# Projection phase: normalisation and bf16 splitting of the activations shared between the Vector, Scalar and GpSimd engines, with the first weight splits and loads moved earlier

A Trainium2 kernel in raw Bass, reviewed for correctness before it was run.

## The reference

~~~python
import numpy as np
import jax
import jax.numpy as jnp
def _softmax(x, axis=-1):
    return jax.nn.softmax(x, axis=axis)
def _gelu(x):
    return jax.nn.gelu(x, approximate=True)
def _silu(x):
    return jax.nn.silu(x)
def _sigmoid(x):
    return jax.nn.sigmoid(x)
def _layernorm(x, axis=-1, eps=1e-05):
    m = jnp.mean(x, axis=axis, keepdims=True)
    v = jnp.var(x, axis=axis, keepdims=True)
    return (x - m) / jnp.sqrt(v + eps)
def _scatter_add(tgt, idx, src, axis=0):
    return tgt.at[idx].add(src)
def _segment_sum(src, seg, n):
    return jax.ops.segment_sum(src, seg, n)
kernel_name = 'mk_conv_preact_d2_conv_nchw8_r2_1a1ac5'
def setup_inputs(seed: int=0):
    np.random.seed(seed)
    _w = jnp.asarray
    def _rec_inputs():
        import jax
        import jax.numpy as jnp
        _gk = jax.random.key(seed)
        x = 7.22e-05 + 1 * jax.random.normal(jax.random.fold_in(_gk, 1), (2, 8, 256, 512), jnp.float32)
        return x
    x = _rec_inputs()
    def _L0_conv_setup():
        import jax, jax.numpy as jnp
        import numpy as np
        import math
        B, C, F, W = (2, 8, 256, 512)
        HEADS = 8
        def _mcl(x, Wm, b):
            return jnp.einsum('bcgw,cfg->bcfw', x, Wm) + b[None, :, :, None]
        def _conv(x, w, b, pad):
            y = jax.lax.conv_general_dilated(x, w, window_strides=(1, 1), padding=[(0, 0), (pad, pad)], dimension_numbers=('NCHW', 'OIHW', 'NCHW'))
            return y + b[None, :, None, None]
        def _rope(t):
            d = t.shape[-1]
            seq = t.shape[-2]
            inv_freq = 1.0 / 10000.0 ** (jnp.arange(0, d, 2, dtype=jnp.float32) / d)
            freqs = jnp.arange(seq, dtype=jnp.float32)[:, None] * inv_freq[None, :]
            emb = jnp.repeat(freqs, 2, axis=-1)
            cos, sin = (jnp.cos(emb), jnp.sin(emb))
            tp = t.reshape(t.shape[:-1] + (d // 2, 2))
            rot = jnp.stack([-tp[..., 1], tp[..., 0]], axis=-1).reshape(t.shape)
            return t * cos.astype(t.dtype) + rot * sin.astype(t.dtype)
        key = jax.random.key(seed)
        ks = jax.random.split(key, 18)
        s = 0.02
        d = {'x': jax.random.normal(ks[0], (B, C, F, W), dtype=jnp.float32)}
        names = ['q', 'k', 'v', 'o']
        for i, n in enumerate(names):
            d['W' + n] = jax.random.normal(ks[1 + 4 * i], (C, F, F), dtype=jnp.float32) * s
            d['b' + n] = jnp.zeros((C, F), dtype=jnp.float32)
            kw = 7 if n != 'o' else 1
            d[n + '_conv_w'] = jax.random.normal(ks[2 + 4 * i], (C, C, 1, kw), dtype=jnp.float32) * s
            d[n + '_conv_b'] = jnp.zeros((C,), dtype=jnp.float32)
        return d
    _L0_conv_all = _L0_conv_setup()
    _L0_conv_in = {k: v for k, v in _L0_conv_all.items() if k in ('Wq', 'bq', 'q_conv_w', 'q_conv_b', 'Wk', 'bk', 'k_conv_w', 'k_conv_b', 'Wv', 'bv', 'v_conv_w', 'v_conv_b', 'Wo', 'bo', 'o_conv_w', 'o_conv_b')}
    del _L0_conv_all
    def _L1_conv_setup():
        import jax, jax.numpy as jnp
        import numpy as np
        PI = np.float32(np.pi)
        def compute_maps(height, width, ky, kx, stride=1, dilation=1):
            az = jnp.linspace(-1.0 + 1.0 / width, 1.0 - 1.0 / width, width, dtype=jnp.float32) * PI
            po = jnp.linspace(1.0 / (2 * height), 1.0 - 1.0 / (2 * height), height, dtype=jnp.float32) * PI
            azimuth, polar = jnp.meshgrid(az[::stride], po[::stride], indexing='xy')
            h, w = azimuth.shape
            sin_a, cos_a = (jnp.sin(azimuth), jnp.cos(azimuth))
            sin_p, cos_p = (jnp.sin(polar), jnp.cos(polar))
            axis_z = jnp.stack([sin_p * sin_a, -cos_p, sin_p * cos_a], axis=-1)
            axis_x = jnp.stack([cos_a, jnp.zeros_like(azimuth), -sin_a], axis=-1)
            axis_y = jnp.stack([cos_p * sin_a, sin_p, cos_p * cos_a], axis=-1)
            xv = jnp.arange(kx, dtype=jnp.float32) - kx // 2
            yv = jnp.arange(ky, dtype=jnp.float32) - ky // 2
            xx, yy = jnp.meshgrid(xv, yv, indexing='xy')
            scale = jnp.float32(dilation) * PI / height
            xyz = axis_z[:, :, None, None, :] + axis_x[:, :, None, None, :] * (xx * scale)[None, None, :, :, None] + axis_y[:, :, None, None, :] * (yy * scale)[None, None, :, :, None]
            xyz = xyz.reshape(h, w, ky * kx, 3)
            polar_s = jnp.arctan2(jnp.sqrt(xyz[..., 0] ** 2 + xyz[..., 2] ** 2), -xyz[..., 1])
            azim_s = jnp.arctan2(xyz[..., 0], xyz[..., 2])
            x_coords = (azim_s + PI) / (2 * PI) * width - 0.5
            y_coords = polar_s / PI * height - 0.5
            return (x_coords, y_coords)
        def bilinear_sample(x, gx, gy):
            B, C, H, W = x.shape
            x0f = jnp.floor(gx)
            y0f = jnp.floor(gy)
            wx = gx - x0f
            wy = gy - y0f
            x0 = x0f.astype(jnp.int32)
            y0 = y0f.astype(jnp.int32)
            x1 = x0 + 1
            y1 = y0 + 1
            x0 = jnp.mod(x0, W)
            x1 = jnp.mod(x1, W)
            y0 = jnp.clip(y0, 0, H - 1)
            y1 = jnp.clip(y1, 0, H - 1)
            xf = x.reshape(B, C, H * W)
            def gather(yi, xi):
                idx = (yi * W + xi).reshape(-1)
                return xf[:, :, idx].reshape(B, C, *yi.shape)
            v = gather(y0, x0) * ((1 - wx) * (1 - wy)) + gather(y0, x1) * (wx * (1 - wy)) + gather(y1, x0) * ((1 - wx) * wy) + gather(y1, x1) * (wx * wy)
            return v
        key = jax.random.key(seed)
        k1, k2, k3 = jax.random.split(key, 3)
        B, C, H, W = (2, 8, 256, 512)
        out_c, ky, kx = (8, 3, 3)
        x = jax.random.normal(k1, (B, C, H, W), dtype=jnp.float32)
        weight = jax.random.normal(k2, (out_c, C, ky, kx), dtype=jnp.float32) * 0.1
        bias = jax.random.normal(k3, (out_c,), dtype=jnp.float32) * 0.05
        return {'x': x, 'weight': weight, 'bias': bias}
    _L1_conv_all = _L1_conv_setup()
    _L1_conv_in = {k: v for k, v in _L1_conv_all.items() if k in ('weight', 'bias')}
    del _L1_conv_all
    return {'x': x, 'L0_conv_Wq': _L0_conv_in['Wq'], 'L0_conv_bq': _L0_conv_in['bq'], 'L0_conv_q_conv_w': _L0_conv_in['q_conv_w'], 'L0_conv_q_conv_b': _L0_conv_in['q_conv_b'], 'L0_conv_Wk': _L0_conv_in['Wk'], 'L0_conv_bk': _L0_conv_in['bk'], 'L0_conv_k_conv_w': _L0_conv_in['k_conv_w'], 'L0_conv_k_conv_b': _L0_conv_in['k_conv_b'], 'L0_conv_Wv': _L0_conv_in['Wv'], 'L0_conv_bv': _L0_conv_in['bv'], 'L0_conv_v_conv_w': _L0_conv_in['v_conv_w'], 'L0_conv_v_conv_b': _L0_conv_in['v_conv_b'], 'L0_conv_Wo': _L0_conv_in['Wo'], 'L0_conv_bo': _L0_conv_in['bo'], 'L0_conv_o_conv_w': _L0_conv_in['o_conv_w'], 'L0_conv_o_conv_b': _L0_conv_in['o_conv_b'], 'L1_conv_weight': _L1_conv_in['weight'], 'L1_conv_bias': _L1_conv_in['bias']}
def reference(x, L0_conv_Wq, L0_conv_bq, L0_conv_q_conv_w, L0_conv_q_conv_b, L0_conv_Wk, L0_conv_bk, L0_conv_k_conv_w, L0_conv_k_conv_b, L0_conv_Wv, L0_conv_bv, L0_conv_v_conv_w, L0_conv_v_conv_b, L0_conv_Wo, L0_conv_bo, L0_conv_o_conv_w, L0_conv_o_conv_b, L1_conv_weight, L1_conv_bias):
    import jax
    import jax.numpy as jnp
    def _L0_conv_ref(x, Wq, bq, q_conv_w, q_conv_b, Wk, bk, k_conv_w, k_conv_b, Wv, bv, v_conv_w, v_conv_b, Wo, bo, o_conv_w, o_conv_b):
        import jax, jax.numpy as jnp
        import numpy as np
        import math
        B, C, F, W = (2, 8, 256, 512)
        HEADS = 8
        def _mcl(x, Wm, b):
            return jnp.einsum('bcgw,cfg->bcfw', x, Wm) + b[None, :, :, None]
        def _conv(x, w, b, pad):
            y = jax.lax.conv_general_dilated(x, w, window_strides=(1, 1), padding=[(0, 0), (pad, pad)], dimension_numbers=('NCHW', 'OIHW', 'NCHW'))
            return y + b[None, :, None, None]
        def _rope(t):
            d = t.shape[-1]
            seq = t.shape[-2]
            inv_freq = 1.0 / 10000.0 ** (jnp.arange(0, d, 2, dtype=jnp.float32) / d)
            freqs = jnp.arange(seq, dtype=jnp.float32)[:, None] * inv_freq[None, :]
            emb = jnp.repeat(freqs, 2, axis=-1)
            cos, sin = (jnp.cos(emb), jnp.sin(emb))
            tp = t.reshape(t.shape[:-1] + (d // 2, 2))
            rot = jnp.stack([-tp[..., 1], tp[..., 0]], axis=-1).reshape(t.shape)
            return t * cos.astype(t.dtype) + rot * sin.astype(t.dtype)
        b, c, h, w = x.shape
        dh = h // HEADS
        def split_heads(y):
            return y.transpose(0, 1, 3, 2).reshape(b, c, w, HEADS, dh).transpose(0, 1, 3, 2, 4)
        q = _rope(split_heads(_conv(_mcl(x, Wq, bq), q_conv_w, q_conv_b, 3)))
        k = _rope(split_heads(_conv(_mcl(x, Wk, bk), k_conv_w, k_conv_b, 3)))
        v = split_heads(_conv(_mcl(x, Wv, bv), v_conv_w, v_conv_b, 3))
        qk = jnp.einsum('bceqd,bcekd->bceqk', q.astype(jnp.float32), k.astype(jnp.float32)) / math.sqrt(h)
        a = jax.nn.softmax(qk, axis=-1)
        o = jnp.einsum('bceqk,bcekd->bceqd', a, v.astype(jnp.float32))
        o = o.transpose(0, 1, 3, 2, 4).reshape(b, c, w, h).transpose(0, 1, 3, 2)
        return _conv(_mcl(o, Wo, bo), o_conv_w, o_conv_b, 0)
    def _L1_conv_ref(x, weight, bias):
        import jax, jax.numpy as jnp
        import numpy as np
        PI = np.float32(np.pi)
        def compute_maps(height, width, ky, kx, stride=1, dilation=1):
            az = jnp.linspace(-1.0 + 1.0 / width, 1.0 - 1.0 / width, width, dtype=jnp.float32) * PI
            po = jnp.linspace(1.0 / (2 * height), 1.0 - 1.0 / (2 * height), height, dtype=jnp.float32) * PI
            azimuth, polar = jnp.meshgrid(az[::stride], po[::stride], indexing='xy')
            h, w = azimuth.shape
            sin_a, cos_a = (jnp.sin(azimuth), jnp.cos(azimuth))
            sin_p, cos_p = (jnp.sin(polar), jnp.cos(polar))
            axis_z = jnp.stack([sin_p * sin_a, -cos_p, sin_p * cos_a], axis=-1)
            axis_x = jnp.stack([cos_a, jnp.zeros_like(azimuth), -sin_a], axis=-1)
            axis_y = jnp.stack([cos_p * sin_a, sin_p, cos_p * cos_a], axis=-1)
            xv = jnp.arange(kx, dtype=jnp.float32) - kx // 2
            yv = jnp.arange(ky, dtype=jnp.float32) - ky // 2
            xx, yy = jnp.meshgrid(xv, yv, indexing='xy')
            scale = jnp.float32(dilation) * PI / height
            xyz = axis_z[:, :, None, None, :] + axis_x[:, :, None, None, :] * (xx * scale)[None, None, :, :, None] + axis_y[:, :, None, None, :] * (yy * scale)[None, None, :, :, None]
            xyz = xyz.reshape(h, w, ky * kx, 3)
            polar_s = jnp.arctan2(jnp.sqrt(xyz[..., 0] ** 2 + xyz[..., 2] ** 2), -xyz[..., 1])
            azim_s = jnp.arctan2(xyz[..., 0], xyz[..., 2])
            x_coords = (azim_s + PI) / (2 * PI) * width - 0.5
            y_coords = polar_s / PI * height - 0.5
            return (x_coords, y_coords)
        def bilinear_sample(x, gx, gy):
            B, C, H, W = x.shape
            x0f = jnp.floor(gx)
            y0f = jnp.floor(gy)
            wx = gx - x0f
            wy = gy - y0f
            x0 = x0f.astype(jnp.int32)
            y0 = y0f.astype(jnp.int32)
            x1 = x0 + 1
            y1 = y0 + 1
            x0 = jnp.mod(x0, W)
            x1 = jnp.mod(x1, W)
            y0 = jnp.clip(y0, 0, H - 1)
            y1 = jnp.clip(y1, 0, H - 1)
            xf = x.reshape(B, C, H * W)
            def gather(yi, xi):
                idx = (yi * W + xi).reshape(-1)
                return xf[:, :, idx].reshape(B, C, *yi.shape)
            v = gather(y0, x0) * ((1 - wx) * (1 - wy)) + gather(y0, x1) * (wx * (1 - wy)) + gather(y1, x0) * ((1 - wx) * wy) + gather(y1, x1) * (wx * wy)
            return v
        out_c, in_c, ky, kx = weight.shape
        H, W = (x.shape[-2], x.shape[-1])
        gx, gy = compute_maps(H, W, ky, kx, stride=1, dilation=1)
        v = bilinear_sample(x, gx, gy)
        w = weight.reshape(out_c, in_c, ky * kx)
        y = jnp.einsum('bchwk,ock->bohw', v, w) + bias[None, :, None, None]
        return y
    def _gn(v, G=4, eps=1e-05):
        B_, C_, H_, W_ = v.shape
        g = v.reshape(B_, G, C_ // G, H_, W_)
        m = jnp.mean(g, axis=(2, 3, 4), keepdims=True)
        s = jnp.var(g, axis=(2, 3, 4), keepdims=True)
        return ((g - m) / jnp.sqrt(s + eps)).reshape(v.shape)
    def _ln_c(v, eps=1e-06):
        m = jnp.mean(v, axis=1, keepdims=True)
        s = jnp.var(v, axis=1, keepdims=True)
        return (v - m) / jnp.sqrt(s + eps)
    def _ln_t(v, eps=1e-05):
        m = jnp.mean(v, axis=-1, keepdims=True)
        s = jnp.var(v, axis=-1, keepdims=True)
        return (v - m) / jnp.sqrt(s + eps)
    def _to_tokens(v):
        B_, C_, H_, W_ = v.shape
        return v.reshape(B_, C_, H_ * W_).transpose(0, 2, 1)
    def _from_tokens(t, like):
        B_, C_, H_, W_ = like.shape
        return t.transpose(0, 2, 1).reshape(B_, C_, H_, W_)
    x = x + _L0_conv_ref(_gn(x), L0_conv_Wq, L0_conv_bq, L0_conv_q_conv_w, L0_conv_q_conv_b, L0_conv_Wk, L0_conv_bk, L0_conv_k_conv_w, L0_conv_k_conv_b, L0_conv_Wv, L0_conv_bv, L0_conv_v_conv_w, L0_conv_v_conv_b, L0_conv_Wo, L0_conv_bo, L0_conv_o_conv_w, L0_conv_o_conv_b)
    x = x + _L1_conv_ref(_gn(x), L1_conv_weight, L1_conv_bias)
    return x
_drawn_inputs = setup_inputs
def setup_inputs(seed=0):
    import zlib
    import numpy as np
    out = dict(_drawn_inputs(seed))
    spreads = {'L0_conv_bq': (0.0, 0.8),
     'L0_conv_q_conv_b': (0.0, 0.8),
     'L0_conv_bk': (0.0, 0.8),
     'L0_conv_k_conv_b': (0.0, 0.8),
     'L0_conv_bv': (0.0, 0.8),
     'L0_conv_v_conv_b': (0.0, 0.8),
     'L0_conv_bo': (0.0, 0.8),
     'L0_conv_o_conv_b': (0.0, 0.1)}
    factors = {'L0_conv_Wq': 8.0,
     'L0_conv_q_conv_w': 8.0,
     'L0_conv_Wk': 8.0,
     'L0_conv_k_conv_w': 8.0,
     'L0_conv_Wv': 8.0,
     'L0_conv_v_conv_w': 8.0,
     'L0_conv_Wo': 8.0,
     'L0_conv_o_conv_w': 8.0,
     'L1_conv_bias': 3.633}
    for name, (base, spread) in spreads.items():
        noise = np.random.default_rng([zlib.crc32(name.encode()), seed]).standard_normal(out[name].shape)
        drawn = base * np.exp(spread * noise) if base else spread * noise
        out[name] = jnp.asarray(drawn.astype(out[name].dtype))
    for name, factor in factors.items():
        out[name] = (out[name] * factor).astype(out[name].dtype)
    return out
~~~

## The kernel before

This version passed the check below.

Parts that the change does not touch are left out, as marked.

~~~python
import math
from contextlib import ExitStack
import numpy as np
import concourse.bass as bass
from concourse import mybir
FP32 = mybir.dt.float32
BF16 = mybir.dt.bfloat16
ALU = mybir.AluOpType
ACT = mybir.ActivationFunctionType
AX = mybir.AxisListType
B, C, F, W = 2, 8, 256, 512
P = 128
HEADS = 8
DH = F // HEADS
GROUPS = 4
CPG = C // GROUPS
FH = F // P
QKV = 3 * F
TAPS = 7
PAD = TAPS // 2
KW = P // C
OW = KW - TAPS + 1
WINDOWS = -(-W // OW)
WPAD = WINDOWS * OW
YROWS = WPAD + 2 * PAD
KR = P // C
OR = KR - 3
BLOCKS = -(-F // OR)
# ... lines 29 to 85 left out
SPHERE_WINDOWS, SPHERE_POLAR, SPHERE_SIDE, SPHERE_CENTRE = sphere_plan()
ENTRIES = SPHERE_SIDE.shape[1] // OR
CHUNK = 32
CHUNKS = -(-ENTRIES // CHUNK)
SPHERE_SIDE, SPHERE_CENTRE = (np.pad(a, ((0, 0), (0, (CHUNKS * CHUNK - ENTRIES) * OR))) for a in (SPHERE_SIDE, SPHERE_CENTRE))
# ... lines 91 to 99 left out
SPHERE_RUNS = sphere_runs()
NEAR = max(abs(s) for blk in SPHERE_WINDOWS for s in blk[3])
POLAR_SLOTS = [(s, r) for blk in SPHERE_POLAR for t in blk[2] for s, r in t]
PAD_L = -min(s for s, _ in POLAR_SLOTS)
PAD_R = max(s for s, _ in POLAR_SLOTS) + 1
TOP = max(r for _, r in POLAR_SLOTS if r < F // 2) + 1
BOTTOM = F - min(r for _, r in POLAR_SLOTS if r >= F // 2)
def rope_tables():
# ... lines 108 to 114 left out
    for t in (cos, sin):
        t = np.tile(np.stack([t * scale, t], 1), (P // DH, 1, 1)).reshape(P, 2, 1, 2, WPAD // 2)
# ... lines 117 to 131 left out
def allocators(nc, ctx):
    def sb(name, shape, dt=FP32):
        return ctx.enter_context(nc.sbuf_tensor(name, shape, dt))
    def ps(name, shape):
        return ctx.enter_context(nc.psum_tensor(name, shape, FP32))
    def sem(name):
        return ctx.enter_context(nc.semaphore(name))
    return sb, ps, sem
def used(n):
    return not isinstance(n, int) or n > 0
def primed(engine, sems, n):
    for s in sems:
        engine.sem_inc(s, n)
def project(nc, T, Y, band, qk_bias, v_bias):
    with ExitStack() as ctx:
        sb, ps, sem = allocators(nc, ctx)
        GT = CPG * FH
        x = sb("p_x", [P, B * C * FH, W])
        xh = sb("p_xh", [P, B * C * FH, W], BF16)
        xl = sb("p_xl", [P, B * C * FH, W], BF16)
        stats = sb("p_stats", [P, B * GROUPS, GT * 6])
        mv = sb("p_mv", [P, B * GROUPS, 2])
        mean = sb("p_mean", [P, B * GROUPS])
        dev = sb("p_dev", [P, B * GROUPS])
        dev2 = sb("p_dev2", [P, B * GROUPS])
        var = sb("p_var", [P, B * GROUPS])
        vare = sb("p_vare", [P, B * GROUPS])
        std = sb("p_std", [P, B * GROUPS])
        rstd = sb("p_rstd", [P, B * GROUPS])
        shift = sb("p_shift", [P, B * GROUPS])
        ones = sb("p_ones", [P, P])
        zero = sb("p_zero", [2 * PAD * C, QKV])
        w = [sb(f"p_w{s}", [P, FH, QKV]) for s in range(2)]
        wh = [sb(f"p_wh{s}", [P, FH, QKV], BF16) for s in range(2)]
        wl = [sb(f"p_wl{s}", [P, FH, QKV], BF16) for s in range(2)]
        bias = [sb(f"p_bias{s}", [P, 2, QKV // 2]) for s in range(2)]
        WT = W // P
        y = [sb(f"p_y{s}", [P, 2, QKV // 2]) for s in range(WT)]
        acc = [ps(f"p_acc{s}", [P, 2, 512]) for s in range(WT)]
        x_in = [sem(f"p_x_in{k}") for k in range(B * GROUPS)]
        w_in = [sem(f"p_w_in{s}") for s in range(2)]
        bias_in = [sem(f"p_bias_in{s}") for s in range(2)]
        w_split = sem("p_w_split")
        wh_done = sem("p_wh_done")
        ones_set = sem("p_ones_set")
        zero_set = sem("p_zero_set")
        zero_out = sem("p_zero_out")
        band_in = sem("p_band_in")
        tile_stats = sem("p_tile_stats")
        group_stats = sem("p_group_stats")
        stat_sums = sem("p_stat_sums")
        dve = sem("p_dve")
        std_ready = sem("p_std_ready")
        normed = sem("p_normed")
        x_hi = sem("p_x_hi")
        x_lo = sem("p_x_lo")
        acc_full = [sem(f"p_acc_full{s}") for s in range(2)]
        y_ready = [sem(f"p_y_ready{s}") for s in range(WT)]
        y_out = [sem(f"p_y_out{s}") for s in range(WT)]
        ORDER = [(b, g) for g in range(GROUPS) for b in range(B)]
        block = ctx.enter_context(nc.Block())
        @block.sync
        def _(sp):
            primed(sp, y_out, 1)
            for k, (b, g) in enumerate(ORDER):
                t0 = (b * C + g * CPG) * FH
                sp.dma_start(x[:, t0:t0 + GT, :],
                             T["x"][b, g * CPG:(g + 1) * CPG].rearrange("c (f p) w -> p (c f) w", p=P)).then_inc(x_in[k], 16)
            sp.wait_ge(zero_set, 1)
            for b in range(B):
                sp.dma_start(Y[b, 0:PAD].rearrange("w c f -> (w c) f"), zero[0:PAD * C]).then_inc(zero_out, 16)
                for r0 in range(PAD + W, YROWS, 2 * PAD):
                    n = min(2 * PAD, YROWS - r0)
                    sp.dma_start(Y[b, r0:r0 + n].rearrange("w c f -> (w c) f"), zero[0:n * C]).then_inc(zero_out, 16)
            for w in range(KW):
                sp.dma_start(band[w * C:(w + 1) * C].rearrange("c k (o w) -> c (k o) w", w=OW),
                             T["taps"][:, :, KW - 1 - w:KW - 1 - w + OW]).then_inc(band_in, 16)
            for kf in range(2 * FH):
                sp.dma_start(qk_bias[:, kf, :],
                             T["qkv_conv_b"][kf // FH:kf // FH + 1].broadcast_to([P, C])).then_inc(band_in, 16)
            sp.dma_start(v_bias[:],
                         T["qkv_conv_b"][2].rearrange("(o w a) -> o w a", w=1, a=1).broadcast_to([C, OW, 1])).then_inc(band_in, 16)
            with sp.Fori(0, C // 2) as i:
                for cc in range(2):
                    for b in range(B):
                        for t in range(WT):
                            sp.wait_ge(y_ready[t], 1 + (i * 2 + cc) * B + b + 1)
                            sp.dma_start(Y[b, PAD + t * P:PAD + (t + 1) * P, bass.ds(i * 2 + cc, 1)].rearrange("w a f -> w (a f)"),
                                         y[t][:].rearrange("p a n -> p (a n)")).then_inc(y_out[t], 16)
            for t in range(WT):
                sp.wait_ge(y_out[t], 1 + 16 * B * C)
            sp.wait_ge(band_in, 16 * (KW + 2 * FH + 1))
            sp.wait_ge(zero_out, 16 * B * (1 + len(range(PAD + W, YROWS, 2 * PAD))))
        @block.scalar
        def _(act):
            for cc in range(2):
                act.dma_start(w[cc][:], T["w_qkv"][cc].rearrange("(h p) n -> p h n", p=P)).then_inc(w_in[cc], 16)
                act.dma_start(bias[cc][:], T["b_qkv"][cc:cc + 1].rearrange("a (h n) -> a h n", h=2)
                              .broadcast_to([P, 2, QKV // 2])).then_inc(bias_in[cc], 16)
            act.wait_ge(dve, 3)
            nc.scalar.activation(std[:], vare[:], ACT.Sqrt).then_inc(std_ready, 1)
            for k, (b, g) in enumerate(ORDER):
                t0 = (b * C + g * CPG) * FH
                act.wait_ge(normed, k + 1)
                nc.scalar.activation(xh[:, t0:t0 + GT, :], x[:, t0:t0 + GT, :], ACT.Copy).then_inc(x_hi, 1)
            def high_part(i, cc):
                act.wait_ge(w_in[cc], 16 * (i + 1))
                act.wait_ge(acc_full[cc], 1 + i * B * WT)
                nc.scalar.activation(wh[cc][:], w[cc][:], ACT.Copy).then_inc(wh_done, 1)
            for cc in range(2):
                high_part(0, cc)
            with act.Fori(1, C // 2) as i:
                for cc in range(2):
                    act.wait_ge(w_split, 2 * i + cc - 1)
                    act.dma_start(w[cc][:], T["w_qkv"][bass.ds(2 * i + cc, 1)].rearrange("a (h p) n -> p (a h) n", p=P)).then_inc(w_in[cc], 16)
                    act.wait_ge(y_ready[WT - 1], 1 + B * (2 * i + cc - 1))
                    act.dma_start(bias[cc][:], T["b_qkv"][bass.ds(2 * i + cc, 1)].rearrange("a (h n) -> a h n", h=2)
                                  .broadcast_to([P, 2, QKV // 2])).then_inc(bias_in[cc], 16)
                    high_part(i, cc)
        @block.gpsimd
        def _(pool):
            nc.gpsimd.memset(ones[:], 1.0 / P).then_inc(ones_set, 1)
            nc.gpsimd.memset(zero[:], 0.0).then_inc(zero_set, 1)
            with pool.Fori(0, C // 2) as i:
                for cc in range(2):
                    pool.wait_ge(wh_done, 2 * i + cc + 1)
                    nc.gpsimd.tensor_tensor(wl[cc][:], w[cc][:], wh[cc][:], ALU.subtract).then_inc(w_split, 1)
        @block.vector
        def _(v):
            primed(v, y_ready, 1)
            for k, (b, g) in enumerate(ORDER):
                t0 = (b * C + g * CPG) * FH
                v.wait_ge(x_in[k], 16)
                for t in range(GT):
                    nc.vector.bn_stats(stats[:, b * GROUPS + g, 6 * t:6 * t + 6], x[:, t0 + t, :]).then_inc(tile_stats, 1)
            v.wait_ge(tile_stats, B * GROUPS * GT)
            for k in range(B * GROUPS):
                nc.vector.bn_aggr(mv[:, k, :], stats[:, k, :]).then_inc(group_stats, 1)
            v.wait_ge(stat_sums, 1)
            nc.vector.tensor_copy(mean[:], acc[WT - 1][:, 0, 0:B * GROUPS]).then_inc(dve, 1)
            nc.vector.tensor_tensor(dev[:], mv[:, :, 0], acc[WT - 1][:, 0, 0:B * GROUPS], ALU.subtract).then_inc(group_stats, 1)
            v.wait_ge(group_stats, B * GROUPS + 1)
            nc.vector.tensor_tensor(dev2[:], dev[:], dev[:], ALU.mult).then_inc(group_stats, 1)
            v.wait_ge(stat_sums, 2)
            nc.vector.tensor_copy(var[:], acc[WT - 1][:, 0, B * GROUPS:2 * B * GROUPS]).then_inc(dve, 1)
            v.wait_ge(dve, 2)
            nc.vector.tensor_scalar(vare[:], var[:], 1e-5, None, ALU.add).then_inc(dve, 1)
            v.wait_ge(std_ready, 1)
            nc.vector.reciprocal(rstd[:], std[:]).then_inc(dve, 1)
            v.wait_ge(dve, 4)
            nc.vector.scalar_tensor_tensor(shift[:], mean[:], -1.0, rstd[:], ALU.mult, ALU.mult).then_inc(dve, 1)
            v.wait_ge(dve, 5)
            def low_part(k):
                b, g = ORDER[k]
                t0 = (b * C + g * CPG) * FH
                v.wait_ge(x_hi, k + 1)
                nc.vector.tensor_tensor(xl[:, t0:t0 + GT, :], x[:, t0:t0 + GT, :], xh[:, t0:t0 + GT, :], ALU.subtract).then_inc(x_lo, 1)
            for k, (b, g) in enumerate(ORDER):
                t0, kg = (b * C + g * CPG) * FH, b * GROUPS + g
                nc.vector.tensor_scalar(x[:, t0:t0 + GT, :], x[:, t0:t0 + GT, :], rstd[:, kg:kg + 1], shift[:, kg:kg + 1],
                                        ALU.mult, ALU.add).then_inc(normed, 1)
                if k:
                    low_part(k - 1)
            low_part(len(ORDER) - 1)
            with v.Fori(0, C // 2) as i:
                for cc in range(2):
                    v.wait_ge(bias_in[cc], 16 * (i + 1))
                    for b in range(B):
                        for t in range(WT):
                            n = (i * 2 + cc) * B + b
                            v.wait_ge(acc_full[cc], 1 + (i * B + b) * WT + t + 1)
                            v.wait_ge(y_out[t], 1 + 16 * n)
                            nc.vector.tensor_tensor(y[t][:], acc[t][:, :, 0:QKV // 2], bias[cc][:], ALU.add).then_inc(y_ready[t], 1)
        @block.tensor
        def _(pe):
            primed(pe, acc_full, 1)
            pe.wait_ge(ones_set, 1)
            pe.wait_ge(group_stats, B * GROUPS)
            nc.tensor.matmul(acc[WT - 1][:, 0, 0:B * GROUPS], ones[:], mv[:, :, 0], start=True, stop=True)
            nc.tensor.matmul(acc[WT - 1][:, 0, B * GROUPS:2 * B * GROUPS], ones[:], mv[:, :, 1], start=True, stop=False).then_inc(stat_sums, 1)
            pe.wait_ge(group_stats, B * GROUPS + 2)
            nc.tensor.matmul(acc[WT - 1][:, 0, B * GROUPS:2 * B * GROUPS], ones[:], dev2[:], start=False, stop=True).then_inc(stat_sums, 1)
            with pe.Fori(0, C // 2) as i:
                for cc in range(2):
                    pe.wait_ge(w_split, 2 * i + cc + 1)
                    for b in range(B):
                        pe.wait_ge(x_lo, i * 2 + b + 1)
                        for t in range(WT):
                            n = (i * 2 + cc) * B + b
                            pe.wait_ge(y_ready[t], 1 + n)
                            for half in range(2):
                                cols = slice(half * (QKV // 2), (half + 1) * (QKV // 2))
                                for fh in range(FH):
                                    tile = bass.ds(i * (2 * FH) + (b * C + cc) * FH + fh, 1)
                                    hi = xh[:, tile, t * P:(t + 1) * P].rearrange("p a n -> p (a n)")
                                    lo = xl[:, tile, t * P:(t + 1) * P].rearrange("p a n -> p (a n)")
                                    out = acc[t][:, half, 0:QKV // 2]
                                    nc.tensor.matmul(out, hi, wh[cc][:, fh, cols], start=fh == 0, stop=False)
                                    nc.tensor.matmul(out, hi, wl[cc][:, fh, cols], start=False, stop=False)
                                    last = nc.tensor.matmul(out, lo, wh[cc][:, fh, cols], start=False, stop=fh == FH - 1)
                            last.then_inc(acc_full[cc], 1)
def convolve(nc, T, Y, QK, V, band, qk_bias, v_bias):
    with ExitStack() as ctx:
        sb, ps, sem = allocators(nc, ctx)
        KF = 2 * FH
        SLOTS = 4
        LOADED = 8
        START = LOADED
        RW = WINDOWS // 4
        BR = WINDOWS // RW
        ROUNDS = B * BR
        CW = 2 * RW * OW
        OI = C // 4
        LEAD = 2
# ... lines 346 to 384 left out
        def _(sp):
            primed(sp, v_stored, START)
            def store_v(b, i, j):
                sp.wait_ge(v_read, START + (b * BR + i) * RW + j + 1)
                sp.dma_start(V[b, :, bass.ds((i * RW + j) * OW, OW), :], vout[j % LOADED][:]).then_inc(v_stored[j % LOADED], 16)
            def load_and_store(b, i):
                for j in range(RW):
                    s = j % LOADED
                    sp.wait_ge(acc_full, freed(b * BR + i, j, LOADED))
                    sp.dma_start(win[s][:], Y[b, bass.ds((i * RW + j) * OW, KW)].rearrange("w c f -> (w c) f")).then_inc(win_in[s], 16)
                    if j >= LOADED:
                        store_v(b, i, j - LOADED)
# ... lines 397 to 424 left out
        def _(v):
# ... lines 426 to 428 left out
            def windows(r, js):
                for j in js:
                    v.wait_ge(acc_full, START + r * RW + j + 1)
                    nc.vector.tensor_tensor(
                        qk[:, bass.ds((r >> 1) & 1, 1), :, :, bass.ds((r & 1) * (RW * OW) + j * OW, OW)].rearrange("p a o k w -> p k (a o) w"),
                        acc_qk[j % SLOTS][:, 0:KF * C * OW].rearrange("p (k o w) -> p k o w", k=KF, w=OW),
                        qk_bias[:].unsqueeze(3).broadcast_to([P, KF, C, OW]), ALU.add).then_inc(qk_read, 1)
            def turn(r, x):
                v.wait_ge(item_taken, item(r, x) + 1)
# ... lines 438 to 444 left out
            def low(r, x):
                v.wait_ge(hi_done, item(r, x) + 1)
                v.wait_ge(lo_stored[x], START + 16 * OI * (r - LEAD))
                nc.vector.tensor_tensor(flat(lo[x]), flat(straight[x]), flat(hi[x]), ALU.subtract).then_inc(lo_done, 1)
            def full_round(r, first=False, convolving=True):
                turn(r, 0)
# ... lines 451 to 476 left out
        @block.gpsimd
        def _(pool):
            pool.wait_ge(tables_in, 32)
            for first in range(LEAD, ROUNDS + LEAD, 2):
                tables = [t[:, (first - LEAD) // 2 % 2:(first - LEAD) // 2 % 2 + 1].broadcast_to([P, OI, KF * CW]) for t in (cos, sin)]
                with pool.Fori(first, first + 2) as r:
                    for x in range(2):
                        pool.wait_ge(turn_done, item(r, x) + 1)
                        nc.gpsimd.tensor_tensor(flat(straight[x]), flat(straight[x]), tables[0], ALU.mult).then_inc(cos_done, 1)
                        nc.gpsimd.tensor_tensor(flat(turned[x]), flat(turned[x]), tables[1], ALU.mult).then_inc(sin_done, 1)
        @block.scalar
        def _(act):
            LAST = ROUNDS + LEAD - 1
# ... lines 490 to 492 left out
            def windows(r, js):
                for j in js:
                    s = j % SLOTS
                    act.wait_ge(acc_full, START + r * RW + j + 1)
                    act.wait_ge(v_stored[j % LOADED], START + 16 * uses(r, j, LOADED))
                    nc.scalar.activation(vout[j % LOADED][:], acc_v[s][0:C * OW, 0:F], ACT.Identity, bias=v_bias[:]).then_inc(v_read, 1)
            def take(r, x, done):
                act.wait_ge(qk_read, START + done)
                act.wait_ge(lo_done, START + item(r, x) - 1)
                nc.scalar.activation(straight[x][:].rearrange("p o k w -> p (o k w)"),
                                     qk[:, bass.ds(((r - LEAD) >> 1) & 1, 1), bass.ds((r & 1) * (2 * OI) + x * OI, OI)].rearrange("p a o k w -> p (a o k w)"),
                                     ACT.Copy).then_inc(item_taken, 1)
            def store(r, x, part, parts, stored):
                b, half, o = ((r - LEAD) >> 2) & 1, ((r - LEAD) >> 1) & 1, (r & 1) * (2 * OI) + x * OI
# ... lines 507 to 509 left out
            def high(r, x):
                act.wait_ge(rope_done, START + item(r, x) + 1)
                act.wait_ge(hi_stored[x], START + 16 * OI * (r - LEAD))
                nc.scalar.activation(flat(hi[x]), flat(straight[x]), ACT.Copy).then_inc(hi_done, 1)
            def store_high(r, x):
                act.wait_ge(hi_done, item(r, x) + 1)
# ... lines 516 to 552 left out
def attend(nc, T, QK, V, Z, mixing):
    with ExitStack() as ctx:
        sb, ps, sem = allocators(nc, ctx)
        wmix, bmix, group, slot, side, centre, w_side, w_centre = mixing
        QT = W // P
        STEPS = HEADS * QT
        CHANNELS = 2
        UNITS = B * CHANNELS
        ITERATIONS = C // CHANNELS
        DV = DH + 1
        KROWS = 3 * DH
        SHIFTED = KROWS + 2
        PROBS = 2
        PARTS = 4
# ... lines 567 to 618 left out
        QK_LOADS = 6
        HI_ACT, LO_DVE, LO_POOL = 3, 1, 3
        SPLIT = STEPS
        EXP = STEPS + 7
        MIX = EXP + 2 * QT + 1
        NORM = MIX + QT
        TAIL = NORM + (HEADS - 1) * QT + 3
        BODY = UNITS * STEPS
# ... lines 627 to 652 left out
        def _(sp):
            sp.dma_start(ident[:], T["ident"]).then_inc(const_in, 16)
            def load(i):
                for u in range(UNITS):
# ... lines 657 to 663 left out
                    if used(unit - 1):
                        sp.wait_ge(v_lo, unit - 1)
                    sp.dma_start(v[u % 2][:], V[s, bass.ds(c, 1), 0:W].rearrange("a (t p) f -> p (a t) f", p=P)).then_inc(v_in[u % 2], 16)
                    if s == B - 1:
                        if used(unit - UNITS + 1):
                            sp.wait_ge(out_kept, 2 * FH * (unit - UNITS + 1))
                        sp.dma_start(wo[u // B][:], T["w_o"][bass.ds(c, 1)].rearrange("a (h p) f -> p (a h) f", p=P)).then_inc(wo_in[u // B], 16)
                        sp.dma_start(bo[u // B][:], T["b_o"][bass.ds(c, 1)].rearrange("a p h -> p (a h)")).then_inc(wo_in[u // B], 16)
            load(0)
            sp.wait_ge(wzero, 1)
            for r in range(KR):
                sp.dma_start(wmix[r * C:(r + 1) * C, r * C:(r + 1) * C], T["w_mix"]).then_inc(mixing_in, 16)
            sp.dma_start(bmix[:], T["b_mix"].rearrange("(a c) n -> a c n", a=1).broadcast_to([KR, C, 1])).then_inc(mixing_in, 16)
            sp.dma_start(group[:], T["same_group"]).then_inc(mixing_in, 16)
            sp.dma_start(slot[:], T["slot"]).then_inc(mixing_in, 16)
            for kx in range(3):
                for ky in range(3):
                    to = w_centre if kx == 1 else w_side
                    p0 = (ky if kx == 1 else kx // 2 * 3 + ky) * KR
                    sp.dma_start(to[p0:p0 + KR], T["w_sphere"][kx, ky:ky + 1].broadcast_to([KR, C, C])).then_inc(mixing_in, 16)
            sp.dma_start(side[:], T["side"]).then_inc(mixing_in, 16)
            sp.dma_start(centre[:], T["centre"]).then_inc(mixing_in, 16)
# ... lines 686 to 689 left out
        def _(pe):
# ... lines 691 to 717 left out
            def mix_step(i, u, h, qt):
                head = HEADS * (UNITS * i + u) + h
                if qt == 0:
# ... lines 721 to 724 left out
                    if used(head - 1):
                        pe.wait_ge(normed, head - 1)
                at = slice(qt * P, (qt + 1) * P)
                for kt in range(QT):
# ... lines 729 to 734 left out
            def tail(i, u, j):
                unit = UNITS * i + u
                if j == 0:
                    pe.wait_ge(normed, HEADS * (unit + 1))
                if used(2 * FH * unit + j):
                    pe.wait_ge(out_kept, 2 * FH * unit + j)
# ... lines 741 to 754 left out
        def _(ve):
# ... lines 756 to 765 left out
            def split_max(i, u):
# ... lines 767 to 770 left out
                ve.wait_ge(max_hi, unit + 1)
                nc.vector.tensor_tensor(low, negmax[u][:], high, ALU.subtract).then_inc(max_split, 1)
            def high_part(i, u, h, kt):
                head = HEADS * (UNITS * i + u) + h
                ve.wait_ge(exp_done, QT * head + kt + 1)
                nc.vector.tensor_copy(ph[h % PARTS][:, kt, :], prob[h % PROBS][:, kt, :]).then_inc(hi_dve, 1)
            def low_part(i, u, h, kt):
                head = HEADS * (UNITS * i + u) + h
                ve.wait_ge(hi_act, HI_ACT * head + kt + 1)
                nc.vector.tensor_tensor(pl[h % PARTS][:, kt, :], prob[h % PROBS][:, kt, :], ph[h % PARTS][:, kt, :],
                                        ALU.subtract).then_inc(lo_dve, 1)
            def invert(i, u, h):
                ve.wait_ge(mixed, QT * (HEADS * (UNITS * i + u) + h + 1))
                nc.vector.reciprocal(inverse[h % 2][:].unsqueeze(2), mix[h % 2][:, :, DH:DV]).then_inc(inverted, 1)
            def norm(i, u, h):
# ... lines 786 to 789 left out
                nc.vector.tensor_tensor(o[u % 2][:, :, h * DH:(h + 1) * DH], mix[h % 2][:, :, 0:DH],
                                        inverse[h % 2][:].unsqueeze(2).broadcast_to([P, QT, DH]), ALU.mult).then_inc(normed, 1)
            pipeline(ve, steps(0, row_max) + units(SPLIT, split_max) + steps(EXP + 1, high_part, kinds=(3,))
                     + steps(EXP + 2, low_part, kinds=(0,)) + heads(NORM, invert) + heads(NORM + 1, norm))
        @block.scalar
        def _(act):
            act.wait_ge(ones_set, UNITS + 2)
            def v_high(i, u):
                unit = UNITS * i + u
                act.wait_ge(v_in[u % 2], 16 * (UNITS // 2 * i + u // 2 + 1))
                if used(unit - 1):
                    act.wait_ge(mixed, STEPS * (unit - 1))
                nc.scalar.activation(vp[u % 2][:, :, 0:DH], v[u % 2][:].rearrange("p t (h d) -> p (t h) d", d=DH), ACT.Copy).then_inc(v_hi, 1)
            def keep_max(i, u):
                unit = UNITS * i + u
                act.wait_ge(max_turned, unit + 1)
                nc.scalar.activation(maxrows[u][:], turned[:], ACT.Copy).then_inc(max_kept, 1)
            def load_max(i, u):
                act.wait_ge(max_kept, UNITS * i + u + 1)
                act.dma_start(q[u][KROWS:SHIFTED], maxrows[u][:]).then_inc(max_in[u], 16)
            def exp(i, u, h, kt):
# ... lines 811 to 818 left out
                nc.scalar.activation(prob[h % PROBS][:, kt, :], col[kt % 2][:], ACT.Exp).then_inc(exp_done, 1)
            def high_part(i, u, h, kt):
                head = HEADS * (UNITS * i + u) + h
                act.wait_ge(exp_done, QT * head + kt + 1)
                nc.scalar.activation(ph[h % PARTS][:, kt, :], prob[h % PROBS][:, kt, :], ACT.Copy).then_inc(hi_act, 1)
            def keep_out(i, u, j):
                unit = UNITS * i + u
                act.wait_ge(out_full, 2 * FH * unit + j + 1)
                if j < FH:
                    nc.scalar.activation(oT[:, j, :], out[:], ACT.Copy).then_inc(out_kept, 1)
                else:
                    if used(unit):
                        act.wait_ge(z_stored[j - FH], 16 * unit)
                    nc.scalar.activation(z[j - FH][:], out[:], ACT.Identity, bias=bo[u // B][:, j - FH:j - FH + 1]).then_inc(out_kept, 1)
            def store_z(i, u, j):
                unit, fo = UNITS * i + u, j - FH
# ... lines 835 to 842 left out
        @block.gpsimd
        def _(pool):
            nc.gpsimd.memset(wmix[:], 0.0).then_inc(wzero, 1)
            def v_low(i, u):
                pool.wait_ge(v_hi, UNITS * i + u + 1)
                nc.gpsimd.tensor_tensor(vp[u % 2][:, :, DV:], v[u % 2][:].rearrange("p t (h d) -> p (t h) d", d=DH),
                                        vp[u % 2][:, :, 0:DH], ALU.subtract).then_inc(v_lo, 1)
            def low_part(i, u, h, kt):
                head = HEADS * (UNITS * i + u) + h
                if kt < HI_ACT:
                    pool.wait_ge(hi_act, HI_ACT * head + kt + 1)
                else:
                    pool.wait_ge(hi_dve, head + 1)
                nc.gpsimd.tensor_tensor(pl[h % PARTS][:, kt, :], prob[h % PROBS][:, kt, :], ph[h % PARTS][:, kt, :],
                                        ALU.subtract).then_inc(lo_pool, 1)
            pipeline(pool, units(EXP - 1, v_low) + steps(EXP + 2, low_part, kinds=(1, 2, 3)))
def residual(nc, T, Z, X1, S, mixing, mat_h, mat_l):
    with ExitStack() as ctx:
        sb, ps, sem = allocators(nc, ctx)
        wmix, bmix, group, slot, side, centre, w_side, w_centre = mixing
        NB = F // KR
        U = 4
        TURNS = NB // 2 // U
        START = 2 * U
# ... lines 867 to 878 left out
        KS = 2 * 3 * KR
        KC = 3 * KR
# ... lines 881 to 909 left out
        def _(sp):
            for b, i, s, n in pairs(sp):
# ... lines 912 to 915 left out
                for t in range(2):
                    sp.dma_start(x[s][:, t, :], T["x"][b, :, bass.ds(((i * U + s) * 2 + t) * KR, KR)].rearrange("c h w -> h c w")).then_inc(x_in[s], 16)
        @block.tensor
        def _(pe):
# ... lines 920 to 936 left out
            nc.tensor.matmul(sums[:, 1, :], group[:], mv[:, :, 1], start=True, stop=False).then_inc(summed, 1)
            pe.wait_ge(dve, 3)
            nc.tensor.matmul(sums[:, 1, :], group[:], small[:, 2, :], start=False, stop=True).then_inc(summed, 1)
        @block.vector
        def _(v):
            primed(v, [x1_ready, mat_lo], START)
            for o in range(C):
                for k, w_, l_ in ((KS, w_side, l_side), (KC, w_centre, l_centre)):
                    nc.vector.tensor_tensor(l_[0:k, o, :].rearrange("p (s c) -> p s c", c=C),
                                            w_[0:k, o, :].unsqueeze(1).broadcast_to([k, KR, C]),
                                            slot[0:k].unsqueeze(2).broadcast_to([k, KR, C]), ALU.mult).then_inc(l_ready, 1)
            def low(e, o, chunk, k):
                v.wait_ge(mat_hi, k + 1)
                nc.vector.tensor_tensor(of_channel(mat_l, o, chunk), made[e][:],
                                        of_channel(mat_h, o, chunk), ALU.subtract).then_inc(mat_lo, 1)
            for b, i, s, n in pairs(v):
                v.wait_ge(x_in[s], 32 * (b * TURNS + i + 1))
# ... lines 954 to 966 left out
            v.wait_ge(summed, 1)
            nc.vector.tensor_copy(small[:, 0, :], sums[:, 0, :]).then_inc(dve, 1)
            nc.vector.tensor_tensor(small[:, 1, :], mv[:, :, 0], sums[:, 0, :], ALU.subtract).then_inc(dve, 1)
            v.wait_ge(dve, 2)
            nc.vector.tensor_tensor(small[:, 2, :], small[:, 1, :], small[:, 1, :], ALU.mult).then_inc(dve, 1)
            v.wait_ge(summed, 2)
            nc.vector.tensor_scalar(small[:, 4, :], sums[:, 1, :], 1e-5, None, ALU.add).then_inc(dve, 1)
            v.wait_ge(std_ready, 1)
            nc.vector.reciprocal(out[:, :, 0], small[:, 5, :]).then_inc(dve, 1)
            v.wait_ge(dve, 5)
            nc.vector.scalar_tensor_tensor(out[:, :, 1], small[:, 0, :], -1.0, out[:, :, 0], ALU.mult, ALU.mult).then_inc(dve, 1)
        @block.scalar
        def _(act):
            primed(act, x1_stored, START)
            def high(e, o, chunk, k):
                act.wait_ge(made_full, k + 1)
                nc.scalar.activation(of_channel(mat_h, o, chunk), made[e][:], ACT.Copy).then_inc(mat_hi, 1)
            for b, i, s, n in pairs(act):
                act.wait_ge(x1_ready, START + 2 * n + 2)
                nc.scalar.activation(x1[s][:, :, 0:NEAR], x1[s][:, :, W:W + NEAR], ACT.Copy).then_inc(wrapped, 1)
                nc.scalar.activation(x1[s][:, :, NEAR + W:], x1[s][:, :, NEAR:2 * NEAR], ACT.Copy).then_inc(wrapped, 1)
                act.wait_ge(wrapped, 2 * n + 2)
                act.dma_start(X1[b, bass.ds((i * U + s) * 2 * KR, 2 * KR)].rearrange("(t h) c w -> (h c) t w", t=2),
                              x1[s][:]).then_inc(x1_stored[s], 16)
                matrices(b, i, s, n, high)
            act.wait_ge(dve, 4)
            nc.scalar.activation(small[:, 5, :], small[:, 4, :], ACT.Sqrt).then_inc(std_ready, 1)
            act.wait_ge(dve, 6)
            act.dma_start(S, out[:]).then_inc(s_stored, 16)
            act.wait_ge(s_stored, 16)
            for s in range(U):
                act.wait_ge(x1_stored[s], START + 16 * B * TURNS)
def sphere(nc, T, X1, XP, S, mat_h, mat_l, out):
    with ExitStack() as ctx:
        sb, ps, sem = allocators(nc, ctx)
        M = OR * C
        WSPAN = W + max(max(blk[3]) - min(blk[3]) for blk in SPHERE_WINDOWS)
# ... lines 1004 to 1024 left out
        NCONST = 2
# ... lines 1026 to 1052 left out
        NW = len(SPHERE_WINDOWS)
# ... lines 1054 to 1057 left out
        def _(sp):
            pieces = ((0, NEAR + W - PAD_L, PAD_L), (PAD_L, NEAR, W), (PAD_L + W, NEAR, PAD_R))
            for to_row, row, rows in ((0, 0, TOP), (TOP, F - BOTTOM, BOTTOM)):
                for to, frm, cols in pieces:
                    sp.dma_start(XP[:, to_row:to_row + rows, :, to:to + cols].rearrange("b h c w -> b (h c) w"),
                                 X1[:, row:row + rows, :, frm:frm + cols].rearrange("b h c w -> b (h c) w")).then_inc(widened, 16)
            sp.dma_start(bias[:], T["b_sphere"].rearrange("(a c) n -> a c n", a=1).broadcast_to([OR, C, 1])).then_inc(consts_in, 16)
            sp.dma_start(norm[:], S).then_inc(consts_in, 16)
            for at, h0, n, r0, shifts, e0 in windows(sp):
                c0, cols = span(shifts)
                for b in range(B):
                    sp.wait_ge(xn_done[b], at)
                    sp.dma_start(raw[b][:, 0:cols], X1[b, bass.ds(r0, KR), :, c0:c0 + cols].rearrange("h c w -> (h c) w")
                                 ).then_inc(raw_in[b], 16)
                    sp.wait_ge(y_ready[b], at)
                    sp.dma_start(res[b][0:n * C], X1[b, bass.ds(h0, n), :, NEAR:NEAR + W].rearrange("h c w -> (h c) w")
                                 ).then_inc(res_in[b], 16)
            for at, h0, n, tiles, before, e0 in polar_blocks():
                for b in range(B):
                    sp.wait_ge(y_ready[b], at)
                    sp.dma_start(res[b][0:n * C], X1[b, h0:h0 + n, :, NEAR:NEAR + W].rearrange("h c w -> (h c) w")
                                 ).then_inc(res_in[b], 16)
        @block.gpsimd
        def _(pool):
            pool.wait_ge(widened, 16 * 6)
            for t, m, k, s, r in polar_loads():
                r = r if r < TOP else r - (F - BOTTOM) + TOP
# ... lines 1085 to 1087 left out
        def _(act):
            act.wait_ge(consts_in, 16 * NCONST)
            def normalise(step, b, source, cols):
                act.wait_ge(xl_done[b], step)
                nc.scalar.activation(xn[b][:, 0:cols], source, ACT.Identity, bias=norm[:, b, 1:2],
                                     scale=norm[:, b, 0:1]).then_inc(xn_done[b], 1)
                act.wait_ge(xn_done[b], step + 1)
                act.wait_ge(acc_full[b], step)
                nc.scalar.activation(xh[b][:, 0:cols], xn[b][:, 0:cols], ACT.Copy).then_inc(xh_done[b], 1)
            def store(at, b, h0, n):
                act.wait_ge(y_ready[b], at + 1)
# ... lines 1099 to 1166 left out
def program(nc, T, out):
    def dram(name, shape, dt=FP32):
        return nc.dram_tensor(name, shape, dt).ap()
    Y = dram("Y", (B, YROWS, C, QKV))
    QK = dram("QK", (B, C, 2, 2, F, WPAD), BF16)
    V = dram("V", (B, C, WPAD, F))
    Z = dram("Z", (B, F, C, W))
    X1 = dram("X1", (B, F, C, NEAR + W + NEAR))
    XP = dram("XP", (B, TOP + BOTTOM, C, PAD_L + W + PAD_R))
    S = dram("S", (P, B, 2))
# ... lines 1177 to 1198 left out
def kernel(**inputs):
# ... lines 1200 to 1221 left out
    for name, v in arrays.items():
        v = np.ascontiguousarray(v)
        ins["in_" + name] = v
        T[name] = nc.dram_tensor("in_" + name, v.shape, mybir.dt.from_np(v.dtype), kind="ExternalInput").ap()
    out = nc.dram_tensor("out", a["x"].shape, mybir.dt.from_np(a["x"].dtype), kind="ExternalOutput").ap()
# ... lines 1227 to 1229 left out
~~~

## The change

The projection phase normalises x in eight (batch, group) pieces and splits each into a bf16 high and low part before the matmuls. The change leaves only the first two pieces on the Vector engine. The Scalar engine normalises the other six in place with a scaled and biased Identity, and GpSimd subtracts to form their low parts between its weight splits. The first weight high parts now run before the statistics are ready, and the second pair of weight loads is issued halfway through the pieces, so the Tensor engine can start sooner and Vector reaches the PSUM evacuation earlier.

~~~diff
--- before.py
+++ after.py
@@ -182,13 +182,15 @@
         stat_sums = sem("p_stat_sums")
         dve = sem("p_dve")
         std_ready = sem("p_std_ready")
         normed = sem("p_normed")
+        normed_late = sem("p_normed_late")
         x_hi = sem("p_x_hi")
         x_lo = sem("p_x_lo")
         acc_full = [sem(f"p_acc_full{s}") for s in range(2)]
         y_ready = [sem(f"p_y_ready{s}") for s in range(WT)]
         y_out = [sem(f"p_y_out{s}") for s in range(WT)]
+        EARLY = 2
         ORDER = [(b, g) for g in range(GROUPS) for b in range(B)]
         block = ctx.enter_context(nc.Block())
         @block.sync
         def _(sp):
@@ -227,36 +229,59 @@
             for cc in range(2):
                 act.dma_start(w[cc][:], T["w_qkv"][cc].rearrange("(h p) n -> p h n", p=P)).then_inc(w_in[cc], 16)
                 act.dma_start(bias[cc][:], T["b_qkv"][cc:cc + 1].rearrange("a (h n) -> a h n", h=2)
                               .broadcast_to([P, 2, QKV // 2])).then_inc(bias_in[cc], 16)
-            act.wait_ge(dve, 3)
-            nc.scalar.activation(std[:], vare[:], ACT.Sqrt).then_inc(std_ready, 1)
-            for k, (b, g) in enumerate(ORDER):
-                t0 = (b * C + g * CPG) * FH
-                act.wait_ge(normed, k + 1)
-                nc.scalar.activation(xh[:, t0:t0 + GT, :], x[:, t0:t0 + GT, :], ACT.Copy).then_inc(x_hi, 1)
+            def load_weights(i, cc):
+                act.wait_ge(w_split, 2 * i + cc - 1)
+                act.dma_start(w[cc][:], T["w_qkv"][bass.ds(2 * i + cc, 1)].rearrange("a (h p) n -> p (a h) n", p=P)).then_inc(w_in[cc], 16)
+            def load_bias(i, cc):
+                act.wait_ge(y_ready[WT - 1], 1 + B * (2 * i + cc - 1))
+                act.dma_start(bias[cc][:], T["b_qkv"][bass.ds(2 * i + cc, 1)].rearrange("a (h n) -> a h n", h=2)
+                              .broadcast_to([P, 2, QKV // 2])).then_inc(bias_in[cc], 16)
             def high_part(i, cc):
                 act.wait_ge(w_in[cc], 16 * (i + 1))
                 act.wait_ge(acc_full[cc], 1 + i * B * WT)
                 nc.scalar.activation(wh[cc][:], w[cc][:], ACT.Copy).then_inc(wh_done, 1)
             for cc in range(2):
                 high_part(0, cc)
-            with act.Fori(1, C // 2) as i:
+            act.wait_ge(dve, 3)
+            nc.scalar.activation(std[:], vare[:], ACT.Sqrt).then_inc(std_ready, 1)
+            act.wait_ge(dve, 5)
+            for k, (b, g) in enumerate(ORDER):
+                t0, kg = (b * C + g * CPG) * FH, b * GROUPS + g
+                if k < EARLY:
+                    act.wait_ge(normed, k + 1)
+                else:
+                    nc.scalar.activation(x[:, t0:t0 + GT, :], x[:, t0:t0 + GT, :], ACT.Identity, bias=shift[:, kg:kg + 1],
+                                         scale=rstd[:, kg:kg + 1]).then_inc(normed_late, 1)
+                    act.wait_ge(normed_late, k - EARLY + 1)
+                nc.scalar.activation(xh[:, t0:t0 + GT, :], x[:, t0:t0 + GT, :], ACT.Copy).then_inc(x_hi, 1)
+                if k == 2 * EARLY - 1:
+                    for cc in range(2):
+                        load_weights(1, cc)
+            for cc in range(2):
+                load_bias(1, cc)
+                high_part(1, cc)
+            with act.Fori(2, C // 2) as i:
                 for cc in range(2):
-                    act.wait_ge(w_split, 2 * i + cc - 1)
-                    act.dma_start(w[cc][:], T["w_qkv"][bass.ds(2 * i + cc, 1)].rearrange("a (h p) n -> p (a h) n", p=P)).then_inc(w_in[cc], 16)
-                    act.wait_ge(y_ready[WT - 1], 1 + B * (2 * i + cc - 1))
-                    act.dma_start(bias[cc][:], T["b_qkv"][bass.ds(2 * i + cc, 1)].rearrange("a (h n) -> a h n", h=2)
-                                  .broadcast_to([P, 2, QKV // 2])).then_inc(bias_in[cc], 16)
+                    load_weights(i, cc)
+                    load_bias(i, cc)
                     high_part(i, cc)
         @block.gpsimd
         def _(pool):
             nc.gpsimd.memset(ones[:], 1.0 / P).then_inc(ones_set, 1)
             nc.gpsimd.memset(zero[:], 0.0).then_inc(zero_set, 1)
-            with pool.Fori(0, C // 2) as i:
+            for i in range(C // 2):
                 for cc in range(2):
                     pool.wait_ge(wh_done, 2 * i + cc + 1)
                     nc.gpsimd.tensor_tensor(wl[cc][:], w[cc][:], wh[cc][:], ALU.subtract).then_inc(w_split, 1)
+                for k in range(EARLY + 2 * i, min(EARLY + 2 * i + 2, len(ORDER))):
+                    b, g = ORDER[k]
+                    t0 = (b * C + g * CPG) * FH
+                    if k == EARLY:
+                        pool.wait_ge(x_lo, EARLY)
+                    pool.wait_ge(x_hi, k + 1)
+                    nc.gpsimd.tensor_tensor(xl[:, t0:t0 + GT, :], x[:, t0:t0 + GT, :], xh[:, t0:t0 + GT, :], ALU.subtract).then_inc(x_lo, 1)
         @block.vector
         def _(v):
             primed(v, y_ready, 1)
             for k, (b, g) in enumerate(ORDER):
@@ -285,15 +310,14 @@
                 b, g = ORDER[k]
                 t0 = (b * C + g * CPG) * FH
                 v.wait_ge(x_hi, k + 1)
                 nc.vector.tensor_tensor(xl[:, t0:t0 + GT, :], x[:, t0:t0 + GT, :], xh[:, t0:t0 + GT, :], ALU.subtract).then_inc(x_lo, 1)
-            for k, (b, g) in enumerate(ORDER):
+            for k, (b, g) in enumerate(ORDER[:EARLY]):
                 t0, kg = (b * C + g * CPG) * FH, b * GROUPS + g
                 nc.vector.tensor_scalar(x[:, t0:t0 + GT, :], x[:, t0:t0 + GT, :], rstd[:, kg:kg + 1], shift[:, kg:kg + 1],
                                         ALU.mult, ALU.add).then_inc(normed, 1)
-                if k:
-                    low_part(k - 1)
-            low_part(len(ORDER) - 1)
+            for k in range(EARLY):
+                low_part(k)
             with v.Fori(0, C // 2) as i:
                 for cc in range(2):
                     v.wait_ge(bias_in[cc], 16 * (i + 1))
                     for b in range(B):
~~~

## The check

The check is the build for the chip, then a run in the instruction-level simulator with its race detector on. The run must end, and the outputs must be finite and agree with the reference within bounds. The ways it can end:

A. it passes
B. a data race: two accesses to the same memory (SBUF, PSUM or DRAM) that nothing orders, a PSUM bank conflict among them
C. a semaphore race: a wait that different increments can meet, or an increment or clear that is not ordered with a wait and can change what the wait sees
D. deadlock or hang: instructions wait on each other for ever, whether the build finds the cycle, the simulator stops, or the run times out
E. NaN or inf turns up in an output or on the way
F. wrong values: finite, but they differ from the reference by more than the check allows
G. a read of memory that was never written or still holds another tile's data, or an access out of bounds
H. the build refuses the kernel: no space, an operand or instruction that the hardware rules do not allow, or a check of the builder such as low-precision accumulation
I. the chip stops the program with an error

## The review, before the run

Constants: `ORDER` has 8 entries with g outermost, GT = 4, WT = 4, B = 2 and `EARLY` = 2. Piece k covers tiles b*16 + 4g to b*16 + 4g + 3. The matmul tile is 4i + 16b + 2cc + fh, so PE trip i, batch b needs exactly piece k = 2i + b.

**`x_lo`, now incremented by two engines.** This place deserves the least trust. Vector makes increments 1 and 2 through `low_part(k)`, and GpSimd makes 3 to 8. GpSimd runs `pool.wait_ge(x_lo, EARLY)` before its first increment, so increment 3 follows increment 2 and the whole sequence is ordered. PE's `pe.wait_ge(x_lo, i * 2 + b + 1)` therefore names one specific piece on each trip. GpSimd writes k = 2,3, then 4,5, then 6,7 for i = 0, 1, 2. The i = 3 range is empty, so the total is 8, which is PE's last wait.

**In-place normalisation on Scalar.**
- The earlier accesses to x are the input DMAs and `bn_stats`. Vector waits on `x_in` and `tile_stats` before any `dve` increment, and Scalar waits for `dve` 5.
- That same value covers `rstd` (4) and `shift` (5). Sqrt runs at `dve` 3 and raises `std_ready`, which releases 4, so there is no cycle.
- Scalar's own read after write is guarded by `act.wait_ge(normed_late, k - EARLY + 1)`, values 1 to 6 against six increments.
- `normed` has two increments and waits 1 and 2.
- The columns use `kg = b * GROUPS + g`, matching the layout of `stats`.
- The Trainium skill's "ScalarE: Activation LUTs" page gives func(scale·in + bias) with per-partition pointer operands. `sphere` already uses the same Identity form, and the arithmetic stays fp32.

**xh and xl.** GpSimd waits `x_hi` ≥ k + 1, which follows both the normalised x and xh. Vector waits `x_hi` 1 and 2. PE reaches xh through `x_lo`. Pieces are disjoint, and nothing writes x afterwards.

**Weight buffers.**
- `load_weights(1, cc)` waits `w_split` ≥ 1 + cc. That means GpSimd has read w[cc], and it had already waited for Scalar's copy through `wh_done`.
- In the loop, i = 2 waits 3 and 4, and i = 3 waits 5 and 6. These are the previous splits of the same slot.
- `high_part(1, cc)` waits `w_in` 32 and `acc_full[cc]` ≥ 9, so PE has finished the old wh and wl. GpSimd's later wl write follows through `wh_done`.
- The two early loads use different semaphores. Each follows a completed wait for 16 on its own semaphore.

**Bias buffers.** `load_bias(1, 0)` waits `y_ready[3]` ≥ 3 and `load_bias(1, 1)` waits 5. These are the values just after batch 1 of trips (0,0) and (0,1), Vector's last reads of those slots. The loop gives 7, 9, 11 and 13, as before.

**Deadlock.**
- `high_part(0, cc)` needs only the weight DMA and PE's primed 1.
- Scalar's eight pieces need Vector's first two and `w_split` 1 and 2, which GpSimd supplies before any x work.
- GpSimd pieces 2 and 3 need `x_lo` 2 and `x_hi` 3 and 4. Neither depends on GpSimd's later work.
- GpSimd then blocks on `wh_done` 3, which needs PE to finish trip (0,0). That trip needs `w_split` 1, `x_lo` 2 and, for batch 1, `y_ready[t]` 2 from Vector.
- PE trip 1 needs `w_split` 3 and 4 and `x_lo` 3 and 4. Trip 2 needs `x_lo` 5 and 6, produced right after `w_split` 4 and before GpSimd's wait for `wh_done` 5. Trip 3 repeats the pattern with 7 and 8.

**PSUM.** `acc[WT - 1]` holds the statistics sums. PE first overwrites it after `x_lo` ≥ 1, which Vector raises after reading those sums.

**Build and shapes.** `bass.ds(2 * i + cc, 1)` now also receives integers. `attend` appears to do the same through `load(0)`. `act.Fori(2, C // 2)` runs trips 2 and 3. One semaphore is added and no SBUF. The new closures use names defined earlier, and the loop variable `w` in the sync function stays local to it.

**GpSimd ordering.** The Trainium skill's "GPSIMD Engine Reference" warns about consecutive Pool instructions that cross cores. Here no GpSimd instruction reads what a previous one wrote.

Chances: A 91%, B 2%, C 2.5%, D 1.5%, E 0.3%, F 1%, G 0.4%, H 1%, I 0.3%.

Forecast: A

## The result

The version passed the check.

## Which parts matter

Each of these was run through the same check:

- the change without its part at lines 231 to 249 (from `act.wait_ge(dve, 3)`) of the kernel before: deadlocked ("DeadlockException: Deadlock detected! / simulate(): machine quiescent with 13 timeline(s) still parked — deadlock: /   core 0 I-15577: parked on SemWait { wait: SyncWait { sync_type: semaphore, id: 129, ant_name: Some("p_y_ready0"), wait_mode: sem_ge_reg, wait_value: None, wait_reg: Some("SP_tmp_101") }, receive_overhead_ns: 0 }")
- the change without its part at lines 259 to 259 (from `@block.vector`) of the kernel before: deadlocked ("DeadlockException: Deadlock detected! / simulate(): machine quiescent with 9 timeline(s) still parked — deadlock: /   core 0 I-1058: parked on DeviceAcquire { device: Engine { engine: Pool, component: WAIT_STAGE }, role: OTHER, parts: DeviceParts { mask: 65535, mode: 0 } }")

## Why

**Increments and waits on the moved pieces balance.** Vector normalises only `ORDER[:EARLY]`, so `normed` reaches 2. Scalar waits on it only under `if k < EARLY`, for 1 and 2. The other six pieces use `normed_late`, with waits 1 to 6 against six increments.

The first run with a part left out shows what this protects. With the old Scalar code at lines 231 to 249, Scalar reaches `act.wait_ge(normed, k + 1)` at k = 2 and asks for 3, which Vector never raises. In that code `high_part(0, cc)` stands after the loop, so `wh_done` stays 0. GpSimd then stops at its wait for `wh_done` 1 and PE at `w_split` 1. Vector stops at `acc_full[0]` 2, and SP at `y_ready[0]` 2, since priming gives only 1. The tool names `p_y_ready0`, which is the far end of this chain; the root is found by counting.

**`x_lo` has two producers, and PE waits on its total.** Vector raises 1 and 2 and GpSimd raises 3 to 8. PE waits `pe.wait_ge(x_lo, i * 2 + b + 1)`, up to 8.

The second run, without GpSimd's block before `@block.vector`, leaves `x_lo` at 2. PE finishes trip i = 0, then stops at `x_lo` 3 at the start of i = 1. By then Scalar has passed `high_part(1, cc)`, and it stops at `load_bias(2, 0)`, which needs `y_ready[WT - 1]` at 7 when it stands at 5. GpSimd stops at `wh_done` 5. The message shows an instruction held at Pool's `WAIT_STAGE` and names no semaphore, so this chain is also by count.

**The order of the `x_lo` increments.** GpSimd runs `pool.wait_ge(x_lo, EARLY)` before its first increment. Its other wait there, `x_hi` 3, does not order it behind Vector's `low_part(1)`, which waits only `x_hi` 2. Without the `EARLY` line an increment from GpSimd could meet PE's wait for 1 or 2 before that piece's xl was written. This was not run.

**The place of `high_part(0, cc)`.** At k = 3 Scalar calls `load_weights(1, cc)`, which waits for `w_split` 1 and 2. GpSimd raises those only after `wh_done` 1 and 2, which Scalar's own `high_part(0, cc)` raises earlier in code order. Had those two calls stayed after the pieces loop, Scalar would have waited on work behind itself. That variant was not run on its own.

**Normalising x in place on Scalar.** `act.wait_ge(dve, 5)` covers both `rstd` (4) and `shift` (5), and all earlier reads of x by `bn_stats`. `act.wait_ge(normed_late, k - EARLY + 1)` orders the copy into xh behind the write of x.

**Reuse of weight and bias slots.** `load_weights` waits for the split that last read w[cc]. `high_part(1, cc)` waits `acc_full[cc]` ≥ 9, which is the primed 1 plus the eight increments of PE's trip i = 0 for that slot. `load_bias(1, cc)` waits `y_ready[WT - 1]` for 3 and 5, after Vector's last use of the slot.

**What the evidence does not settle.** The runs show that the Scalar part and GpSimd's xl part are both needed with the rest. They do not test any single wait inside either part, nor the unrolled GpSimd loop by itself, nor whether the kernel is faster.

## On a chip

The simulator pass does not show that six pieces normalised by Identity on the real Scalar engine match Vector's results to the last bit: the Trainium skill's "ScalarE: Activation LUTs" page describes one fused multiply-add before the table and a 1 ULP generation budget for identity. No chip run or timing is shown, so the speed of the new split rests on nothing shown.

## The review in hindsight

The forecast was right. The step that decided it was the `x_lo` count: Vector makes 1 and 2, GpSimd 3 to 8, `pool.wait_ge(x_lo, EARLY)` joins the two, and PE's last wait is 8. The run without GpSimd's xl block deadlocked, which agrees with that count, though its message names no semaphore.

The deadlock walk also held, including the point that pieces 4 and 5 come right after `w_split` 4 and before GpSimd's wait for `wh_done` 5. It said that the eight Scalar pieces need `w_split` 1 and 2, "which GpSimd supplies before any x work". It had already noted that `high_part(0, cc)` needs only the weight DMA and PE's primed 1, which together close that chain. No real flaw was found.

## What to carry to other kernels

When part of a loop's work moves to another engine, list every semaphore the loop raised and recount its total against each consumer's last wait; both runs with a part left out stopped because one total fell short. The semaphore in the deadlock message may be only the far end of the chain, as `p_y_ready0` was here, so walk each engine's code back to the first wait whose count can never arrive. Check too that an engine does not wait on work that needs something later in its own code.
